# Last-row output correction: C's last row broadcast by DMA, end states transposed on the PE, weighted sum moved to the vector engine

A Trainium2 kernel in raw Bass, reviewed for correctness before it was run.

## The reference

~~~python
import numpy as np
import jax
import jax.numpy as jnp
def _softmax(x, axis=-1):
    return jax.nn.softmax(x, axis=axis)
def _gelu(x):
    return jax.nn.gelu(x, approximate=True)
def _silu(x):
    return jax.nn.silu(x)
def _sigmoid(x):
    return jax.nn.sigmoid(x)
def _layernorm(x, axis=-1, eps=1e-05):
    m = jnp.mean(x, axis=axis, keepdims=True)
    v = jnp.var(x, axis=axis, keepdims=True)
    return (x - m) / jnp.sqrt(v + eps)
def _scatter_add(tgt, idx, src, axis=0):
    return tgt.at[idx].add(src)
def _segment_sum(src, seg, n):
    return jax.ops.segment_sum(src, seg, n)
kernel_name = 'mk_seq_preln_d1_jaxref_r2_4bee9c'
def setup_inputs(seed: int=0):
    np.random.seed(seed)
    _w = jnp.asarray
    def _L0_attn_setup():
        import jax, jax.numpy as jnp
        import numpy as np
        D_MODEL = 512
        D_STATE = 16
        D_CONV = 4
        EXPAND = 2
        CHUNK = 128
        D_INNER = D_MODEL * EXPAND
        BATCH = 2
        SEQLEN = 1024
        EPS = 1e-10
        LOG_CLAMP = 80.0
        def _forward(x, in_proj_w, conv_w, conv_b, x_proj_w, dt_w, dt_b, A_log, D_param, out_proj_w):
            Bsz, Lseq, _ = x.shape
            xz = x @ in_proj_w.T
            xi, z = jnp.split(xz, 2, axis=-1)
            xt = jnp.transpose(xi, (0, 2, 1))
            xt = jax.lax.conv_general_dilated(xt, conv_w, window_strides=(1,), padding=[(D_CONV - 1, 0)], dimension_numbers=('NCH', 'OIH', 'NCH'), feature_group_count=D_INNER) + conv_b[None, :, None]
            xc = jax.nn.silu(jnp.transpose(xt, (0, 2, 1)))
            xp = xc @ x_proj_w.T
            delta = jax.nn.softplus(xp[..., 0:1] * dt_w[:, 0] + dt_b)
            Bp = xp[..., 1:D_STATE + 1]
            Cp = xp[..., D_STATE + 1:]
            A = -jnp.exp(A_log)
            n_chunks = Lseq // CHUNK
            def resh(t):
                return jnp.transpose(t.reshape(Bsz, n_chunks, CHUNK, t.shape[-1]), (1, 0, 2, 3))
            xs = (resh(xc), resh(delta), resh(Bp), resh(Cp))
            h0 = jnp.zeros((Bsz, D_INNER, D_STATE), x.dtype)
            def step(h, inp):
                x_c, d_c, B_c, C_c = inp
                A_bar = jnp.exp(d_c[..., None] * A)
                BX = d_c[..., None] * B_c[:, :, None, :] * x_c[..., None]
                log_A_cum = jnp.cumsum(jnp.log(jnp.maximum(A_bar, EPS)), axis=1)
                A_cum = jnp.exp(jnp.minimum(log_A_cum, LOG_CLAMP))
                A_cum_sh = jnp.concatenate([jnp.ones_like(A_cum[:, :1]), A_cum[:, :-1]], axis=1)
                wcum = jnp.cumsum(BX / jnp.maximum(A_cum_sh, EPS), axis=1)
                h_chunk = A_cum * wcum / jnp.maximum(A_bar, EPS) + h[:, None] * A_cum
                y_c = jnp.einsum('bls,blds->bld', C_c, h_chunk) + D_param * x_c
                return (h_chunk[:, -1], y_c)
            _, ys = jax.lax.scan(step, h0, xs)
            y = jnp.transpose(ys, (1, 0, 2, 3)).reshape(Bsz, Lseq, D_INNER)
            y = y * jax.nn.silu(z)
            return y @ out_proj_w.T
        key = jax.random.key(seed)
        ks = jax.random.split(key, 7)
        s = 0.02
        x = jax.random.normal(ks[0], (BATCH, SEQLEN, D_MODEL), jnp.float32)
        in_proj_w = jax.random.normal(ks[1], (2 * D_INNER, D_MODEL), jnp.float32) * s
        conv_w = jax.random.normal(ks[2], (D_INNER, 1, D_CONV), jnp.float32) * 0.2
        conv_b = jnp.zeros((D_INNER,), jnp.float32)
        x_proj_w = jax.random.normal(ks[3], (2 * D_STATE + 1, D_INNER), jnp.float32) * s
        dt_w = jax.random.normal(ks[4], (D_INNER, 1), jnp.float32)
        dt_b = jax.random.normal(ks[5], (D_INNER,), jnp.float32) * 0.1
        A_log = jnp.log(jnp.arange(1, D_STATE + 1, dtype=jnp.float32))
        D_param = jnp.ones((D_INNER,), jnp.float32)
        out_proj_w = jax.random.normal(ks[6], (D_MODEL, D_INNER), jnp.float32) * s
        return {'x': x, 'in_proj_w': in_proj_w, 'conv_w': conv_w, 'conv_b': conv_b, 'x_proj_w': x_proj_w, 'dt_w': dt_w, 'dt_b': dt_b, 'A_log': A_log, 'D_param': D_param, 'out_proj_w': out_proj_w}
    _L0_attn_in = _L0_attn_setup()
    def _L0_ffn_setup():
        import jax, jax.numpy as jnp
        import numpy as np
        INT8_MAX = 127.0
        def _absmax_scale(x, axes):
            amax = jnp.max(jnp.abs(x), axis=axes, keepdims=True)
            return jnp.maximum(amax, 1e-12) / INT8_MAX
        key = jax.random.key(seed)
        k1, k2 = jax.random.split(key)
        lhs = jax.random.normal(k1, (4, 4096, 512), dtype=jnp.float32)
        rhs = jax.random.normal(k2, (512, 512), dtype=jnp.float32)
        return {'lhs': lhs, 'rhs': rhs}
    _L0_ffn_in = _L0_ffn_setup()
    _d = {'L0_attn_x': _L0_attn_in['x'], 'L0_attn_in_proj_w': _L0_attn_in['in_proj_w'], 'L0_attn_conv_w': _L0_attn_in['conv_w'], 'L0_attn_conv_b': _L0_attn_in['conv_b'], 'L0_attn_x_proj_w': _L0_attn_in['x_proj_w'], 'L0_attn_dt_w': _L0_attn_in['dt_w'], 'L0_attn_dt_b': _L0_attn_in['dt_b'], 'L0_attn_A_log': _L0_attn_in['A_log'], 'L0_attn_D_param': _L0_attn_in['D_param'], 'L0_attn_out_proj_w': _L0_attn_in['out_proj_w'], 'L0_ffn_rhs': _L0_ffn_in['rhs']}
    _x0 = _d['L0_attn_x']
    _d['L0_attn_x'] = jax.random.normal(jax.random.fold_in(jax.random.key(seed), 1), (8, 1024, 512), dtype=_x0.dtype)
    del _x0
    return _d
def reference(L0_attn_x, L0_attn_in_proj_w, L0_attn_conv_w, L0_attn_conv_b, L0_attn_x_proj_w, L0_attn_dt_w, L0_attn_dt_b, L0_attn_A_log, L0_attn_D_param, L0_attn_out_proj_w, L0_ffn_rhs):
    def _L0_attn_ref(x, in_proj_w, conv_w, conv_b, x_proj_w, dt_w, dt_b, A_log, D_param, out_proj_w):
        import jax, jax.numpy as jnp
        import numpy as np
        D_MODEL = 512
        D_STATE = 16
        D_CONV = 4
        EXPAND = 2
        CHUNK = 128
        D_INNER = D_MODEL * EXPAND
        BATCH = 2
        SEQLEN = 1024
        EPS = 1e-10
        LOG_CLAMP = 80.0
        def _forward(x, in_proj_w, conv_w, conv_b, x_proj_w, dt_w, dt_b, A_log, D_param, out_proj_w):
            Bsz, Lseq, _ = x.shape
            xz = x @ in_proj_w.T
            xi, z = jnp.split(xz, 2, axis=-1)
            xt = jnp.transpose(xi, (0, 2, 1))
            xt = jax.lax.conv_general_dilated(xt, conv_w, window_strides=(1,), padding=[(D_CONV - 1, 0)], dimension_numbers=('NCH', 'OIH', 'NCH'), feature_group_count=D_INNER) + conv_b[None, :, None]
            xc = jax.nn.silu(jnp.transpose(xt, (0, 2, 1)))
            xp = xc @ x_proj_w.T
            delta = jax.nn.softplus(xp[..., 0:1] * dt_w[:, 0] + dt_b)
            Bp = xp[..., 1:D_STATE + 1]
            Cp = xp[..., D_STATE + 1:]
            A = -jnp.exp(A_log)
            n_chunks = Lseq // CHUNK
            def resh(t):
                return jnp.transpose(t.reshape(Bsz, n_chunks, CHUNK, t.shape[-1]), (1, 0, 2, 3))
            xs = (resh(xc), resh(delta), resh(Bp), resh(Cp))
            h0 = jnp.zeros((Bsz, D_INNER, D_STATE), x.dtype)
            def step(h, inp):
                x_c, d_c, B_c, C_c = inp
                A_bar = jnp.exp(d_c[..., None] * A)
                BX = d_c[..., None] * B_c[:, :, None, :] * x_c[..., None]
                log_A_cum = jnp.cumsum(jnp.log(jnp.maximum(A_bar, EPS)), axis=1)
                A_cum = jnp.exp(jnp.minimum(log_A_cum, LOG_CLAMP))
                A_cum_sh = jnp.concatenate([jnp.ones_like(A_cum[:, :1]), A_cum[:, :-1]], axis=1)
                wcum = jnp.cumsum(BX / jnp.maximum(A_cum_sh, EPS), axis=1)
                h_chunk = A_cum * wcum / jnp.maximum(A_bar, EPS) + h[:, None] * A_cum
                y_c = jnp.einsum('bls,blds->bld', C_c, h_chunk) + D_param * x_c
                return (h_chunk[:, -1], y_c)
            _, ys = jax.lax.scan(step, h0, xs)
            y = jnp.transpose(ys, (1, 0, 2, 3)).reshape(Bsz, Lseq, D_INNER)
            y = y * jax.nn.silu(z)
            return y @ out_proj_w.T
        return _forward(x, in_proj_w, conv_w, conv_b, x_proj_w, dt_w, dt_b, A_log, D_param, out_proj_w)
    def _L0_ffn_ref(lhs, rhs):
        import jax, jax.numpy as jnp
        import numpy as np
        INT8_MAX = 127.0
        def _absmax_scale(x, axes):
            amax = jnp.max(jnp.abs(x), axis=axes, keepdims=True)
            return jnp.maximum(amax, 1e-12) / INT8_MAX
        lhs_scale = _absmax_scale(lhs, (2,))
        rhs_scale = _absmax_scale(rhs, (0,))
        q_lhs = jnp.clip(jnp.round(lhs / lhs_scale), -INT8_MAX, INT8_MAX).astype(jnp.int8)
        q_rhs = jnp.clip(jnp.round(rhs / rhs_scale), -INT8_MAX, INT8_MAX).astype(jnp.int8)
        acc = jax.lax.dot_general(q_lhs, q_rhs, (((2,), (0,)), ((), ())), preferred_element_type=jnp.int32)
        return acc.astype(jnp.float32) * lhs_scale * rhs_scale
    x = L0_attn_x
    x = x + _L0_attn_ref(_layernorm(x, axis=-1), L0_attn_in_proj_w, L0_attn_conv_w, L0_attn_conv_b, L0_attn_x_proj_w, L0_attn_dt_w, L0_attn_dt_b, L0_attn_A_log, L0_attn_D_param, L0_attn_out_proj_w)
    x = x + _L0_ffn_ref(_layernorm(x, axis=-1), L0_ffn_rhs)
    return x
_drawn_inputs = setup_inputs
def setup_inputs(seed=0):
    import zlib
    import numpy as np
    out = dict(_drawn_inputs(seed))
    spreads = {'L0_attn_conv_b': (0.0, 0.587), 'L0_attn_D_param': (1.0, 0.6)}
    factors = {'L0_attn_in_proj_w': 2.889,
     'L0_attn_conv_w': 3.083,
     'L0_attn_x_proj_w': 8.0,
     'L0_attn_dt_w': 8.0,
     'L0_attn_dt_b': 8.0,
     'L0_attn_A_log': 8.0,
     'L0_attn_out_proj_w': 2.746,
     'L0_ffn_rhs': 3.433}
    for name, (base, spread) in spreads.items():
        noise = np.random.default_rng([zlib.crc32(name.encode()), seed]).standard_normal(out[name].shape)
        drawn = base * np.exp(spread * noise) if base else spread * noise
        out[name] = jnp.asarray(drawn.astype(out[name].dtype))
    for name, factor in factors.items():
        out[name] = (out[name] * factor).astype(out[name].dtype)
    return out
~~~

## The kernel before

This version passed the check below.

Parts that the change does not touch are left out, as marked.

~~~python
from contextlib import ExitStack
import numpy as np
import concourse.bass as bass
from concourse import mybir
F32 = mybir.dt.float32
BF16 = mybir.dt.bfloat16
I32 = mybir.dt.int32
ALU = mybir.AluOpType
ACT = mybir.ActivationFunctionType
AX = mybir.AxisListType
P = 128
BATCH, SEQ, D = 8, 1024, 512
DI = 1024
NS = 16
TAPS = 4
KD, KI = D // P, DI // P
HALF = 512
CHUNKS = SEQ // P
TILES = BATCH * CHUNKS
PAIRS = TILES // 2
PARITY_ROWS = TILES // 2 * P
NPROJ = 2 * NS + 1
NH = NS + 1
GATE_ROW = 16 * KI
FIRST_PARTS = 8
EPS = 1e-10
LN_EPS = float(np.log(np.float32(EPS)))
LN_TOP = -LN_EPS
NORM_EPS = 1e-5
INT8_MAX = 127.0
ROUND = 12582912.0
JOIN = 2.0 ** -5
_HALF_WIDTH = JOIN / (1.0 + 0.75 ** 0.5)
_A = 0.5 - 6.0 * _HALF_WIDTH ** 2 / 16.0
_B = 1.0 / 3.0 - 12.0 * 0.75 ** 0.5 * _HALF_WIDTH / 16.0
SQUARE_SCALE = _B ** 0.5
SQUARE_BIAS = -_A / (2.0 * SQUARE_SCALE)
SQUARE_ADD = 1.0 - SQUARE_BIAS ** 2
NORM_DVE = ("stats", "mean_var", "var_eps", "square", "refine", "rstd", "xn")
NORM_ACT = ("log", "guess", "xnT")
NORM_PE = ("xnT",)
FRONT_DVE = ("halo_in", "tap0a", "tap1a", "tap2a", "tap0b", "tap1b", "tap2b", "halo_out", "b_rows", "c_rows", "c_last", "dt_lin", "under", "poly",
             "log1p", "delta", "dx")
FRONT_ACT = ("xi0", "xi1", "xiT0", "tap3a", "xiT1", "tap3b", "z0", "xcT", "proj", "xc0", "abs", "exp", "over", "xc1",
             "square", "ln", "z1", "total0", "total1", "ct")
FRONT_PE = ("xi0", "xi1", "xiT0", "xiT1", "z0", "proj", "xc0", "xc1", "z1", "total0", "total1", "ct")
FRONT_POOL = ("skip",)
END_DVE = ("gate", "habs", "fixg", "flag", "fixed", "x2", "stats", "mean_var", "var_eps", "square", "refine", "rstd",
           "xn2", "amax", "scale", "inv", "scaled", "out")
END_ACT = ("yT0", "yT1", "log", "guess", "q_rounded", "q", "qT")
END_PE = ("hT", "yT0", "yT1", "flag", "attn", "qT", "ffn")
class Tile:
    def __init__(self, p, parity):
        self.p, self.parity = p, parity
# ... lines 55 to 61 left out
ROOM_POOL = (0, 1, 2, 3, 4, 5, 6, 7, 8, 9, 10, 11, 12, 13, 14, 15)
AFTER_FRONT = {5: "tap1a", 6: "tap0b", 7: "halo_out", 10: "dt_lin", 11: "under", 12: "log1p", 13: "delta", 14: "dx"}
EXP_AND_LN = "natural_log_exp_and_others"
# ... lines 65 to 75 left out
def mamba_block(nc, x, w_in, conv_w, conv_b, w_x, dt_w, dt_b, a_log, d_skip, w_out, rhs_t, out):
    with ExitStack() as ctx:
        def sb(name, shape, dt=F32):
            return ctx.enter_context(nc.sbuf_tensor(name, shape, dt))
        def ps(name, shape, dt=F32):
            return ctx.enter_context(nc.psum_tensor(name, shape, dt))
        def sem(name):
            return ctx.enter_context(nc.semaphore(name))
# ... lines 84 to 94 left out
        ident = sb("ident", [P, P])
        ident_bf = sb("ident_bf", [P, P], BF16)
        tri_before = sb("tri_before", [P, P])
        tri_upto = sb("tri_upto", [P, P])
        ones = sb("ones", [P, P])
        not_last = sb("not_last", [P, 1])
        last_marks = sb("last_marks", [P, NS])
        keep = sb("keep", [P, PAIRS])
        rq = sb("rq", [P, KD, D], BF16)
        rscale = sb("rscale", [P, D])
        rcol = sb("rcol", [P, KD])
        rinv = sb("rinv", [P, KD])
        curve = sb("curve", [P, 7])
# ... lines 108 to 114 left out
        xi = sb("xi", [P, DI])
        xiT = sb("xiT", [P, KI, TAPS - 1 + P])
        halo = [sb(f"halo{i}", [P, KI, TAPS - 1]) for i in range(2)]
        conv = sb("conv", [P, KI, P])
        xcT = sb("xcT", [P, KI, P])
        proj = sb("proj", [P, NPROJ])
        clast = sb("clast", [P, NS])
        gate = [sb(f"gate{i}", [P, DI]) for i in range(2)]
        crow = [sb(f"crow{i}", [P, NS]) for i in range(2)]
        brow = [sb(f"brow{i}", [P, NS]) for i in range(2)]
        ct = [sb(f"ct{i}", [NS, 2, P]) for i in range(2)]
        delta = [sb(f"delta{i}", [P, DI]) for i in range(2)]
        dx = [sb(f"dx{i}", [P, DI]) for i in range(2)]
        total = sb("total", [P, DI])
        ygT = sb("ygT", [P, KI, P])
        over = sb("over", [P, KI, P])
        step = [sb(f"step{i}", [P, DI]) for i in range(2)]
# ... lines 132 to 139 left out
        hmain = [hrows[i][32:32 + NS, :] for i in range(2)]
        hfirst = sb("hfirst", [P, DI])
        csel = sb("csel", [NS, P])
        xres = sb("xres", [P, D])
        hm = sb("hm", [P, 1])
        gate_last = sb("gate_last", [P, KI])
        fix_gated = sb("fix_gated", [P, KI])
        flag = sb("flag", [1, 2], I32)
        x2 = sb("x2", [P, D])
        xn2 = sb("xn2", [P, D])[:, :]
        estat = sb("estat", [P, 6])
        emv = sb("emv", [P, 2])
        esmall = sb("esmall", [P, 8])
# ... lines 153 to 168 left out
        state = ps("state", [P, DI])
        fbank = ps("fbank", [P, HALF])
        ebank = ps("ebank", [P, HALF])
        turned_all = cum[0][:, :].bitcast(BF16)
        blocks4 = fbank[:, :].rearrange("p (k t) -> p k t", t=P)
        eblocks4 = ebank[:, :].rearrange("p (k t) -> p k t", t=P)
        ends = ebank[:, 0:KI * NH].rearrange("p (k j) -> p k j", j=NH)
        conv_loaded = sem("conv_loaded")
        a_loaded = sem("a_loaded")
        win_loaded = [sem(f"win_loaded{i}") for i in range(3)]
        rhs_loaded = sem("rhs_loaded")
        proj_loaded = sem("proj_loaded")
        dt_loaded = sem("dt_loaded")
# ... lines 182 to 209 left out
        term_ready = sem("term_ready")
        added = sem("added")
        abar_ready = sem("abar_ready")
        gate_ready = sem("gate_ready")
        gate_row_loaded = sem("gate_row_loaded")
        carry_in = sem("carry_in")
        state_full = sem("state_full")
        last_saved = [sem(f"last_saved{i}") for i in range(2)]
        hend_copied = sem("hend_copied")
        hfirst_loaded = sem("hfirst_loaded")
        carry_logs = sem("carry_logs")
        carry_sums = sem("carry_sums")
        carry_decays = sem("carry_decays")
# ... lines 223 to 259 left out
        def _(sp):
# ... lines 261 to 280 left out
            def finish(t):
# ... lines 282 to 294 left out
                if earlier is not None:
                    wait(end_pe, at(END_PE, earlier, "hT"))
                    wait(hfirst_loaded, 16 * FIRST_PARTS * (t.n - 1))
                sp.dma_start(hend[t.parity], hmain[t.parity]).then_inc(hend_copied, 16)
            def load_first(t, part):
                earlier = t.shift(-2)
                if part == 0:
                    wait(hend_copied, 16 * (earlier.n + 1))
                    wait(carry_in, t.n)
                rows = P // FIRST_PARTS
                sp.dma_start(hfirst[part * rows:(part + 1) * rows, :],
                             hend[t.parity][0:1, :].unsqueeze(1).to_broadcast([1, rows, DI])).then_inc(hfirst_loaded, 16)
            def load_gate_row(t, part):
                prev = t.shift(-1)
                if part == 0:
                    wait(gate_ready, t.n + 1)
                if part == 0 and prev is not None:
                    wait(end_dve, at(END_DVE, prev, "fixg"))
                for k in (2 * part, 2 * part + 1):
                    sp.dma_start(gate_last[:, k:k + 1], gate[t.parity][P - 1:P, k * P:(k + 1) * P].unsqueeze(2))\
                        .then_inc(gate_row_loaded, 16)
            def body(t, more, more2):
                prev, nxt = t.shift(-1), t.shift(1)
                if prev is not None:
                    finish(prev)
                if more2:
                    load_x(t.shift(2))
                for s in range(NS - 1):
                    save_last(t, s)
                    if s == 3 and prev is not None and prev.shift(-1) is not None:
                        store(prev.shift(-1))
                    if s == 6 and prev is not None:
                        load_residual(prev)
                    if 2 <= s < 2 + FIRST_PARTS and prev is not None and more:
                        load_first(nxt, s - 2)
                    if s in (10, 11, 12, 13):
                        load_gate_row(t, s - 10)
            def start():
                w_rows = w_in.rearrange("(k p) e -> p k e", p=P)
                load_x(Tile(0, 0))
                sp.dma_start(neg_a[:, :], a_log.partition_broadcast(P)).then_inc(a_loaded, 16)
                sp.dma_start(win[:, :, 0:HALF], w_rows[:, :, 0:HALF]).then_inc(win_loaded[0], 16)
                sp.dma_start(win[:, :, HALF:DI], w_rows[:, :, HALF:DI]).then_inc(win_loaded[1], 16)
                sp.dma_start(cw[:, :, :], conv_w.rearrange("(k p) t -> p k t", p=P)).then_inc(conv_loaded, 16)
                sp.dma_start(cb[:, :], conv_b).then_inc(conv_loaded, 16)
                sp.dma_start(rhs_sb, rhs_t.rearrange("(k p) n -> p k n", p=P)).then_inc(rhs_loaded, 16)
                load_x(Tile(0, 1))
                sp.dma_start(win[:, :, DI:], w_rows[:, :, DI:]).then_inc(win_loaded[2], 16)
                sp.dma_start(wx[:, :, :], w_x.rearrange("(k p) j -> p k j", p=P)).then_inc(proj_loaded, 16)
                sp.dma_start(dtw[:, :], dt_w.partition_broadcast(P)).then_inc(dt_loaded, 16)
                sp.dma_start(dtb[:, :], dt_b.partition_broadcast(P)).then_inc(dt_loaded, 16)
                sp.dma_start(dskip[:, :], d_skip.partition_broadcast(P)).then_inc(skip_loaded, 16)
                sp.dma_start(wout[:, :, :], w_out.rearrange("(k p) n -> p k n", p=P)).then_inc(wout_loaded, 16)
            def end(t):
                finish(t)
# ... lines 350 to 352 left out
            whole(sp, start, body, end)
            sp.wait_ge(out_stored, 16 * TILES)
        @block.gpsimd
        def _(pool):
            nc.gpsimd.memset(flag[:, :], 0)
            nc.gpsimd.memset(ones[:, :], 1.0)
            nc.gpsimd.memset(ident[:, :], 0.0)
            nc.gpsimd.memset(hfirst[:, :], 0.0)
            nc.gpsimd.memset(last_marks[:, :], 0.0)
            for column, value in ((square_bias, SQUARE_BIAS), (below, -JOIN), (above, 1.0 + JOIN), (ln_join, 0.0),
                                  (round_up, ROUND), (round_back, -ROUND), (ln_top, LN_TOP)):
                nc.gpsimd.memset(column, value)
            for h in halo:
                nc.gpsimd.memset(h[:, :, :], 0.0)
            for h in hrows:
                nc.gpsimd.memset(h[:, :], 0.0)
            nc.gpsimd.memset(keep[:, :], 1.0).then_inc(consts_pool, 1)
            pool.wait_ge(consts_pool, 1)
            nc.gpsimd.memset(keep[:, 0:PAIRS:CHUNKS], 0.0)
            nc.gpsimd.affine_select(out=ident[:, :], in_=ident[:, :], compare_op=ALU.not_equal, fill=1.0, base=0,
                                    pattern=[[-1, P]], channel_multiplier=1)
            nc.gpsimd.affine_select(out=tri_before[:, :], in_=ones[:, :], compare_op=ALU.is_gt, fill=0.0, base=0,
                                    pattern=[[1, P]], channel_multiplier=-1)
            nc.gpsimd.affine_select(out=tri_upto[:, :], in_=ones[:, :], compare_op=ALU.is_ge, fill=0.0, base=0,
                                    pattern=[[1, P]], channel_multiplier=-1)
            nc.gpsimd.affine_select(out=last_marks[:, :], in_=last_marks[:, :], compare_op=ALU.not_equal, fill=1.0, base=NH - P,
                                    pattern=[[-1, NS]], channel_multiplier=1).then_inc(consts_pool, 1)
            pool.wait_ge(consts_pool, 2)
            nc.gpsimd.affine_select(out=last_marks[:, :], in_=last_marks[:, :], compare_op=ALU.not_equal, fill=-1.0, base=1 - P,
                                    pattern=[[0, NS]], channel_multiplier=1).then_inc(consts_pool, 1)
            pool.wait_ge(consts_pool, 3)
            def skip(t):
                earlier = t.shift(-2)
                pool.wait_ge(front_act, at(FRONT_ACT, t, "xc1"))
                if earlier is not None:
                    pool.wait_ge(end_dve, at(END_DVE, earlier, "gate"))
                if t.shift(-1) is None:
                    pool.wait_ge(skip_loaded, 16)
                pool.wait_ge(front_dve, at(FRONT_DVE, t, "poly"))
                stand(pool)
                nc.gpsimd.tensor_tensor(acc[t.parity][:, :], xc[:, :], dskip[:, :], ALU.mult).then_inc(front_pool, 1)
            def limit_step(t, s):
                if s == 0 and t.shift(-1) is None:
                    pool.wait_ge(limit_ready, 3)
                if s == 0:
                    pool.wait_ge(front_dve, at(FRONT_DVE, t, "delta"))
                user, old = before(t, s, 2)
                if user is not None:
# ... lines 401 to 493 left out
        def _(act):
# ... lines 495 to 552 left out
            def front_gate(t, h):
                earlier = t.shift(-2)
                if earlier is not None:
                    act.wait_ge(end_dve, at(END_DVE, earlier, "gate"))
                    act.wait_ge(gate_row_loaded, GATE_ROW * (t.n - 1))
                evacuate(t, f"z{h}", gate[t.parity][:, h * HALF:(h + 1) * HALF])
            def gate_silu(t):
                act.wait_ge(front_act, at(FRONT_ACT, t, "z1"))
                nc.scalar.activation(gate[t.parity][:, :], gate[t.parity][:, :], ACT.Silu).then_inc(gate_ready, 1)
            def front_xcT(t):
                prev = t.shift(-1)
                act.wait_ge(front_dve, at(FRONT_DVE, t, "tap2b"))
                if prev is not None and prev.shift(-1) is not None:
                    act.wait_ge(end_pe, at(END_PE, prev.shift(-1), "yT1"))
                if prev is not None:
                    act.wait_ge(state_full, prev.n + 1)
                nc.scalar.activation(xcT[:, :, :], conv[:, :, :], ACT.Silu).then_inc(front_act, 1)
            def front_proj(t):
                prev = t.shift(-1)
                if prev is not None:
                    act.wait_ge(front_dve, at(FRONT_DVE, prev, "dt_lin"))
                evacuate(t, "proj", proj[:, :], fbank[:, 0:NPROJ])
            def front_abs(t):
                act.wait_ge(front_dve, at(FRONT_DVE, t, "dt_lin"))
                nc.scalar.activation(dt_y[:, :], dt_lin, ACT.Abs).then_inc(front_act, 1)
            def front_exp(t):
                act.wait_ge(front_act, at(FRONT_ACT, t, "abs"))
                nc.scalar.activation(dt_y[:, :], dt_y[:, :], ACT.Exp, scale=-1.0).then_inc(front_act, 1)
            def front_over(t):
                act.wait_ge(front_act, at(FRONT_ACT, t, "exp"))
                nc.scalar.activation(dt_over, dt_y[:, :], ACT.Relu, bias=below).then_inc(front_act, 1)
            def front_log(t):
                act.wait_ge(front_act, at(FRONT_ACT, t, "over"))
                nc.scalar.activation(dt_over, dt_over, ACT.Ln, bias=above).then_inc(front_act, 1)
            def front_square(t):
                earlier = t.shift(-2)
                act.wait_ge(front_dve, at(FRONT_DVE, t, "under"))
                if earlier is not None:
                    act.wait_ge(end_dve, at(END_DVE, earlier, "gate"))
                nc.scalar.activation(acc[t.parity][:, :], dt_y[:, :], ACT.Square, bias=square_bias, scale=SQUARE_SCALE)\
                    .then_inc(front_act, 1)
            def front_xc(t, h):
                act.wait_ge(front_dve, at(FRONT_DVE, t, "halo_out"))
                evacuate(t, f"xc{h}", xc[:, h * HALF:(h + 1) * HALF])
            def front_ct(t):
                earlier = t.shift(-2)
                if earlier is not None:
                    act.wait_ge(end_pe, at(END_PE, earlier, "hT"))
                    act.wait_ge(carry_logs, carry_at(earlier))
                evacuate(t, "ct", ct[t.parity][:, :, :], fbank[0:NS, 0:2 * P].rearrange("s (a t) -> s a t", a=2))
            def front_total(t, h):
                prev = t.shift(-1)
                if prev is not None:
                    act.wait_ge(growth_ready, slot_at(prev, NS - 1))
                evacuate(t, f"total{h}", total[:, h * HALF:(h + 1) * HALF], (fbank, ebank)[h][:, :])
            def decay_once(t):
                act.wait_ge(step_ready, slot_at(t, 0))
                act.wait_ge(front_pe, at(FRONT_PE, t, "xc1"))
                nc.scalar.activation(abar, step[0][:, :], ACT.Exp, scale=neg_a[:, 0:1]).then_inc(abar_ready, 1)
            def end_yT(t, h):
                act.wait_ge(end_pe, at(END_PE, t, f"yT{h}"))
                nc.scalar.activation(ygT[:, 4 * h:4 * h + 4, :], ebank[:, :].rearrange("p (k t) -> p k t", t=P),
                                     ACT.Copy).then_inc(end_act, 1)
            def end_guess(t):
                guess_rstd(t, esmall, (end_dve, end_act), (END_DVE, END_ACT))
            def end_q(t):
                act.wait_ge(end_dve, at(END_DVE, t, "inv"))
                nc.scalar.activation(xn2, xn2, ACT.Identity, bias=round_up, scale=esmall[:, 7:8]).then_inc(end_act, 1)
                act.wait_ge(end_act, at(END_ACT, t, "q_rounded"))
                nc.scalar.activation(q_bf[:, :], xn2, ACT.Identity, bias=round_back).then_inc(end_act, 1)
            def end_qT(t):
# ... lines 624 to 765 left out
                end_guess(t)
                end_q(t)
                end_qT(t)
            whole(act, start, body, end)
        @block.tensor
        def _(pe):
            pe.wait_ge(consts_pool, 3)
            def consts_turned():
                pe.wait_ge(consts_dve, 5)
                for k in range(KD):
                    for j in range(KD):
                        last = nc.tensor.transpose(turned_all[:, k * D + j * P:k * D + (j + 1) * P],
                                                   rq_rows[:, j, k * P:(k + 1) * P], ident_bf[:, :])
# ... lines 779 to 784 left out
            def front_free(t, name):
                k = FRONT_PE.index(name)
                if k > 0:
                    pe.wait_ge(front_act, at(FRONT_ACT, t, FRONT_PE[k - 1]))
                elif t.shift(-1) is not None:
                    pe.wait_ge(front_act, at(FRONT_ACT, t.shift(-1), "ct"))
            def turn4(src, bank=fbank):
                for j in range(4):
                    last = nc.tensor.transpose(bank[:, j * P:(j + 1) * P], src(j), ident[:, :])
# ... lines 794 to 802 left out
            def front_in(t, name, col, part):
# ... lines 804 to 811 left out
                if part == 1:
                    last.then_inc(front_pe, 1)
            def front_xiT(t, h):
                front_free(t, f"xiT{h}")
                turn4(lambda j: xi[:, (4 * h + j) * P:(4 * h + j + 1) * P]).then_inc(front_pe, 1)
            def front_proj(t):
                pe.wait_ge(front_act, at(FRONT_ACT, t, "xcT"))
                if t.shift(-1) is None:
                    pe.wait_ge(proj_loaded, 16)
                front_free(t, "proj")
                for k in range(KI):
                    last = nc.tensor.matmul(fbank[:, 0:NPROJ], xcT[:, k, :], wx[:, k, :], start=(k == 0), stop=(k == KI - 1))
                last.then_inc(front_pe, 1)
            def front_xc(t, h):
                front_free(t, f"xc{h}")
                turn4(lambda j: xcT[:, 4 * h + j, :]).then_inc(front_pe, 1)
            def front_ct(t):
                front_free(t, "ct")
                pe.wait_ge(front_dve, at(FRONT_DVE, t, "c_last"))
                nc.tensor.transpose(fbank[0:NS, 0:P], crow[t.parity][:, :], ident[:, :])
                nc.tensor.transpose(fbank[0:NS, P:2 * P], clast[:, :], ident[:, :]).then_inc(front_pe, 1)
            def front_total(t, h):
                earlier = t.shift(-2)
                pe.wait_ge(front_dve, at(FRONT_DVE, t, "delta"))
                if h == 1 and t.shift(-1) is None:
                    pe.wait_ge(consts_act, 4)
                if h == 0:
                    front_free(t, "total0")
                elif earlier is not None:
                    pe.wait_ge(end_dve, at(END_DVE, earlier, "x2"))
                nc.tensor.matmul((fbank, ebank)[h][:, :], tri_before[:, :], delta[t.parity][:, h * HALF:(h + 1) * HALF],
                                 start=True, stop=True).then_inc(front_pe, 1)
            emptied = {"hT": (end_dve, END_DVE, "fixg"), "flag": (end_dve, END_DVE, "flag"), "yT0": (end_act, END_ACT, "yT0"),
                       "yT1": (end_act, END_ACT, "yT1"), "attn": (end_dve, END_DVE, "x2"),
                       "qT": (end_act, END_ACT, "qT"), "ffn": (end_dve, END_DVE, "scaled")}
            def end_free(t, name):
                k = END_PE.index(name)
                tile = t if k > 0 else t.shift(-1)
                if tile is not None:
                    s, steps, step_name = emptied[END_PE[k - 1]]
                    pe.wait_ge(s, at(steps, tile, step_name))
            def end_hT(t):
                pe.wait_ge(hend_copied, 16 * (t.n + 1))
                if t.shift(-1) is None:
                    pe.wait_ge(norm_act, at(NORM_ACT, t.shift(2), "xnT"))
                end_free(t, "hT")
                stand(pe)
                for k in range(KI):
                    last = nc.tensor.matmul(ends[:, k, :], hend[t.parity][:, k * P:(k + 1) * P], ct[t.parity][:, 1, P - NH:],
                                            start=True, stop=True)
                last.then_inc(end_pe, 1)
            def end_flag(t):
                end_free(t, "flag")
                nc.tensor.matmul(ebank[0:1, 0:1], hm[:, 0:1], ones[:, 0:1], start=True, stop=True).then_inc(end_pe, 1)
            def end_yT(t, h):
                pe.wait_ge(end_dve, at(END_DVE, t, "gate"))
                end_free(t, f"yT{h}")
                for j in range(4):
                    last = nc.tensor.transpose(ebank[:, j * P:(j + 1) * P], yg[:, (4 * h + j) * P:(4 * h + j + 1) * P], ident[:, :])
                last.then_inc(end_pe, 1)
            def end_attn(t, part):
                if part == 0 and t.shift(-1) is None:
                    pe.wait_ge(wout_loaded, 16)
                if part == 0:
                    pe.wait_ge(end_dve, at(END_DVE, t, "fixed"))
                    end_free(t, "attn")
                for k in (2 * part, 2 * part + 1):
# ... lines 879 to 1023 left out
            whole(pe, start, body, end)
        @block.vector
        def _(dve):
            def done(ins, s, value):
                ins.then_inc(s, 1)
                dve.wait_ge(s, value)
            dve.wait_ge(consts_pool, 3)
            nc.vector.tensor_copy(ident_bf[:, :], ident[:, :])
            nc.vector.tensor_scalar(not_last[:, :], ident[:, P - 1:P], -1.0, 1.0, ALU.mult, ALU.add)
            def consts_a():
                dve.wait_ge(consts_act, 2)
                nc.vector.tensor_scalar(neg_a[:, :], pos_a[:, :], -1.0, None, ALU.mult).then_inc(limit_ready, 1)
                done(nc.vector.reciprocal(limit[:, :], pos_a[:, :]), limit_ready, 2)
                nc.vector.tensor_scalar(limit[:, :], limit[:, :], -LN_EPS, None, ALU.mult).then_inc(limit_ready, 1)
            def consts_rhs():
                dve.wait_ge(rhs_loaded, 16)
# ... lines 1040 to 1044 left out
                done(last, consts_dve, 4)
                nc.vector.tensor_scalar(rq_rows, rhs_sb, -ROUND, None, ALU.add).then_inc(consts_dve, 1)
                for j in range(KD):
                    nc.vector.tensor_scalar(rdiags[j], ident[:, :], rcol[:, j:j + 1], None, ALU.mult).then_inc(consts_dve, 1)
            def moments(t, src, stats, mv, small, s, steps):
                done(nc.vector.bn_stats(stats[:, :], src), s, at(steps, t, "stats"))
                stand(dve)
# ... lines 1052 to 1090 left out
            def front_halo_out(t):
                dve.wait_ge(front_act, at(FRONT_ACT, t, "xiT1"))
                nc.vector.tensor_copy(halo[t.parity][:, :, :], xiT[:, :, P:]).then_inc(front_dve, 1)
            def front_rows(t):
                prev, earlier = t.shift(-1), t.shift(-2)
                dve.wait_ge(front_act, at(FRONT_ACT, t, "proj"))
                if earlier is not None:
                    dve.wait_ge(term_ready, slot_at(earlier, NS - 1))
                if prev is not None:
                    dve.wait_ge(front_pe, at(FRONT_PE, prev, "ct"))
                nc.vector.tensor_copy(brow[t.parity][:, :], proj[:, 1:1 + NS]).then_inc(front_dve, 1)
                last_row = ident[:, P - 1:P]
                c = proj[:, 1 + NS:NPROJ]
                nc.vector.scalar_tensor_tensor(out=crow[t.parity][:, :], in0=c, scalar=not_last[:, :],
                                               in1=last_row.to_broadcast([P, NS]), op0=ALU.mult, op1=ALU.add).then_inc(front_dve, 1)
                nc.vector.scalar_tensor_tensor(out=clast[:, :], in0=c, scalar=last_row, in1=last_marks[:, :],
                                               op0=ALU.mult, op1=ALU.add).then_inc(front_dve, 1)
            def front_dt(t):
                dve.wait_ge(front_act, at(FRONT_ACT, t, "xcT"))
                if t.shift(-1) is None:
                    dve.wait_ge(dt_loaded, 32)
                nc.vector.scalar_tensor_tensor(out=dt_lin, in0=dtw[:, :], scalar=proj[:, 0:1], in1=dtb[:, :],
                                               op0=ALU.mult, op1=ALU.add).then_inc(front_dve, 1)
            def front_under(t):
                dve.wait_ge(front_act, at(FRONT_ACT, t, "over"))
                nc.vector.tensor_scalar(dt_y[:, :], dt_y[:, :], JOIN, None, ALU.min).then_inc(front_dve, 1)
            def front_log1p(t):
                dve.wait_ge(front_act, at(FRONT_ACT, t, "square"))
                done(nc.vector.scalar_tensor_tensor(out=dt_y[:, :], in0=acc[t.parity][:, :], scalar=SQUARE_ADD, in1=dt_y[:, :],
                                                    op0=ALU.add, op1=ALU.mult), front_dve, at(FRONT_DVE, t, "poly"))
                dve.wait_ge(front_act, at(FRONT_ACT, t, "ln"))
                nc.vector.scalar_tensor_tensor(out=dt_y[:, :], in0=dt_over, scalar=ln_join, in1=dt_y[:, :], op0=ALU.subtract,
                                               op1=ALU.add).then_inc(front_dve, 1)
            def front_delta(t):
                earlier = t.shift(-2)
                dve.wait_ge(front_dve, at(FRONT_DVE, t, "log1p"))
                if earlier is not None:
                    dve.wait_ge(step_ready, slot_at(earlier, NS - 1))
# ... lines 1129 to 1132 left out
            def front_dx(t):
                earlier = t.shift(-2)
                dve.wait_ge(front_act, at(FRONT_ACT, t, "xc1"))
                dve.wait_ge(front_dve, at(FRONT_DVE, t, "delta"))
                if earlier is not None:
                    dve.wait_ge(source_ready, slot_at(earlier, NS - 1))
                nc.vector.tensor_tensor(dx[t.parity][:, :], delta[t.parity][:, :], xc[:, :], ALU.mult).then_inc(front_dve, 1)
            def carry_first(t):
                dve.wait_ge(abar_ready, t.n + 1)
                if t.shift(-2) is not None:
                    dve.wait_ge(hfirst_loaded, 16 * FIRST_PARTS * (t.n - 1))
                nc.vector.scalar_tensor_tensor(out=abar, in0=abar, scalar=keep[:, bass.ds(t.p, 1)], in1=hfirst[:, :],
                                               op0=ALU.mult, op1=ALU.mult).then_inc(carry_in, 1)
            def end_gate(t):
                dve.wait_ge(added, slot_at(t, NS - 1))
                dve.wait_ge(carry_added, carry_at(t))
                dve.wait_ge(gate_ready, t.n + 1)
                nc.vector.tensor_tensor(yg, acc[t.parity][:, :], gate[t.parity][:, :], ALU.mult).then_inc(end_dve, 1)
            def end_h(t):
                dve.wait_ge(end_pe, at(END_PE, t, "hT"))
                dve.wait_ge(gate_row_loaded, GATE_ROW * (t.n + 1))
                nc.vector.tensor_reduce(hm[:, 0:1], ends[:, :, 1:NS], AX.XY, ALU.max, apply_absolute_value=True).then_inc(end_dve, 1)
                nc.vector.tensor_tensor(fix_gated[:, :], ends[:, :, NS], gate_last[:, :], ALU.mult).then_inc(end_dve, 1)
            def end_fixed(t):
                dve.wait_ge(end_act, at(END_ACT, t, "yT1"))
                dve.wait_ge(end_dve, at(END_DVE, t, "fixg"))
                nc.vector.tensor_tensor(ygT[:, :, P - 1], ygT[:, :, P - 1], fix_gated[:, :], ALU.add).then_inc(end_dve, 1)
            def end_flag(t):
                dve.wait_ge(carry_added, carry_at(t))
                dve.wait_ge(carry_decays, carry_at(t))
                dve.wait_ge(carry_saved, 16 * carry_at(t))
                dve.wait_ge(carry_products, carry_at(t))
                dve.wait_ge(end_pe, at(END_PE, t, "flag"))
                after = keep[0:1, bass.ds(t.p + 1, 1)] if not (isinstance(t.p, int) and t.p == PAIRS - 1) else keep[0:1, 0:1]
                nc.vector.tensor_scalar(flag[0:1, t.parity:t.parity + 1], ebank[0:1, 0:1], after, 0.0, ALU.mult, ALU.is_gt)\
                    .then_inc(end_dve, 1)
            def end_x2(t):
                dve.wait_ge(end_pe, at(END_PE, t, "attn"))
                dve.wait_ge(residual_loaded, 16 * (t.n + 1))
                nc.vector.tensor_tensor(x2[:, :], ebank[:, :], xres[:, :], ALU.add).then_inc(end_dve, 1)
            def end_moments(t):
                dve.wait_ge(end_dve, at(END_DVE, t, "x2"))
# ... lines 1175 to 1203 left out
            def term_of(t, s):
# ... lines 1205 to 1213 left out
                nc.vector.scalar_tensor_tensor(out=term[s % 2][:, :], in0=state[:, :], scalar=crow[t.parity][:, s:s + 1],
                                               in1=decay[s % 4][:, :], op0=ALU.mult, op1=ALU.mult).then_inc(term_ready, 1)
            def add(t, s):
                sums = acc[t.parity][:, :]
                if s == 0:
# ... lines 1219 to 1221 left out
                dve.wait_ge(term_ready, slot_at(t, s))
                nc.vector.tensor_tensor(sums, sums, term[s % 2][:, :], ALU.add).then_inc(added, 1)
            def finish(t):
                with dve.If(other_carries(dve, t)):
                    for s in range(1, NS):
                        if s > 1:
                            dve.wait_ge(carry_added, carry_at(t, s - 1))
                            dve.wait_ge(carry_saved, 16 * carry_at(t, s - 1))
                            dve.wait_ge(carry_products, carry_at(t, s - 1))
                        stand(dve)
                        nc.vector.tensor_scalar(csel[:, :], ct[t.parity][:, 0, :], ident[0:NS, s:s + 1],
                                                keep[0:NS, bass.ds(t.p, 1)], ALU.mult, ALU.mult)
                        nc.vector.tensor_scalar(carried[:, :], delta[t.parity][:, :], neg_a[:, s:s + 1], LN_EPS,
                                                ALU.mult, ALU.max).then_inc(carry_logs, 1)
                        dve.wait_ge(carry_products, carry_at(t, s))
                        stand(dve)
                        nc.vector.tensor_tensor(carried[:, :], state[:, :], carried[:, :], ALU.mult).then_inc(carry_terms, 1)
                with dve.Else():
                    skip_carries(dve, t, carry_logs)
# ... lines 1241 to 1343 left out
def kernel(L0_attn_x, L0_attn_in_proj_w, L0_attn_conv_w, L0_attn_conv_b, L0_attn_x_proj_w, L0_attn_dt_w,
# ... lines 1345 to 1364 left out
    args = [nc.dram_tensor(name, a.shape, F32, kind="ExternalInput").ap() for name, a in arrays.items()]
    out = nc.dram_tensor("out_x", (BATCH * SEQ, D), F32, kind="ExternalOutput").ap()
# ... lines 1367 to 1370 left out
~~~

## The change

Row 127 of each tile is computed with C replaced by 1 so that its terms can be saved as the end state, and a correction `sum_s (C_s - 1) * h_s` is added afterwards. The correction used to come from an extra column of the `ends` matmul, built through `clast`, `last_marks` and a second half of `ct`. Now the SP queue broadcasts the last row of C from `proj` into a double-buffered `c_end`, and the PE only transposes `hend` into `ends`. The vector engine forms `(c_end - 1) * ends`, sums over the states and gates the result, which removes one vector instruction and one transpose from the front of every tile.

~~~diff
--- before.py
+++ after.py
@@ -19,9 +19,8 @@
 TILES = BATCH * CHUNKS
 PAIRS = TILES // 2
 PARITY_ROWS = TILES // 2 * P
 NPROJ = 2 * NS + 1
-NH = NS + 1
 GATE_ROW = 16 * KI
 FIRST_PARTS = 8
 EPS = 1e-10
 LN_EPS = float(np.log(np.float32(EPS)))
@@ -38,15 +37,15 @@
 SQUARE_ADD = 1.0 - SQUARE_BIAS ** 2
 NORM_DVE = ("stats", "mean_var", "var_eps", "square", "refine", "rstd", "xn")
 NORM_ACT = ("log", "guess", "xnT")
 NORM_PE = ("xnT",)
-FRONT_DVE = ("halo_in", "tap0a", "tap1a", "tap2a", "tap0b", "tap1b", "tap2b", "halo_out", "b_rows", "c_rows", "c_last", "dt_lin", "under", "poly",
+FRONT_DVE = ("halo_in", "tap0a", "tap1a", "tap2a", "tap0b", "tap1b", "tap2b", "halo_out", "b_rows", "c_rows", "dt_lin", "under", "poly",
              "log1p", "delta", "dx")
 FRONT_ACT = ("xi0", "xi1", "xiT0", "tap3a", "xiT1", "tap3b", "z0", "xcT", "proj", "xc0", "abs", "exp", "over", "xc1",
              "square", "ln", "z1", "total0", "total1", "ct")
 FRONT_PE = ("xi0", "xi1", "xiT0", "xiT1", "z0", "proj", "xc0", "xc1", "z1", "total0", "total1", "ct")
 FRONT_POOL = ("skip",)
-END_DVE = ("gate", "habs", "fixg", "flag", "fixed", "x2", "stats", "mean_var", "var_eps", "square", "refine", "rstd",
+END_DVE = ("gate", "habs", "fix_parts", "fix_sum", "fixg", "flag", "fixed", "x2", "stats", "mean_var", "var_eps", "square", "refine", "rstd",
            "xn2", "amax", "scale", "inv", "scaled", "out")
 END_ACT = ("yT0", "yT1", "log", "guess", "q_rounded", "q", "qT")
 END_PE = ("hT", "yT0", "yT1", "flag", "attn", "qT", "ffn")
 class Tile:
@@ -97,9 +96,8 @@
         tri_before = sb("tri_before", [P, P])
         tri_upto = sb("tri_upto", [P, P])
         ones = sb("ones", [P, P])
         not_last = sb("not_last", [P, 1])
-        last_marks = sb("last_marks", [P, NS])
         keep = sb("keep", [P, PAIRS])
         rq = sb("rq", [P, KD, D], BF16)
         rscale = sb("rscale", [P, D])
         rcol = sb("rcol", [P, KD])
@@ -117,13 +115,13 @@
         halo = [sb(f"halo{i}", [P, KI, TAPS - 1]) for i in range(2)]
         conv = sb("conv", [P, KI, P])
         xcT = sb("xcT", [P, KI, P])
         proj = sb("proj", [P, NPROJ])
-        clast = sb("clast", [P, NS])
+        c_end = [sb(f"c_end{i}", [P, NS]) for i in range(2)]
         gate = [sb(f"gate{i}", [P, DI]) for i in range(2)]
         crow = [sb(f"crow{i}", [P, NS]) for i in range(2)]
         brow = [sb(f"brow{i}", [P, NS]) for i in range(2)]
-        ct = [sb(f"ct{i}", [NS, 2, P]) for i in range(2)]
+        ct = [sb(f"ct{i}", [NS, P]) for i in range(2)]
         delta = [sb(f"delta{i}", [P, DI]) for i in range(2)]
         dx = [sb(f"dx{i}", [P, DI]) for i in range(2)]
         total = sb("total", [P, DI])
         ygT = sb("ygT", [P, KI, P])
@@ -142,8 +140,10 @@
         csel = sb("csel", [NS, P])
         xres = sb("xres", [P, D])
         hm = sb("hm", [P, 1])
         gate_last = sb("gate_last", [P, KI])
+        fix_parts = sb("fix_parts", [P, KI, NS])
+        fix_sum = sb("fix_sum", [P, KI])
         fix_gated = sb("fix_gated", [P, KI])
         flag = sb("flag", [1, 2], I32)
         x2 = sb("x2", [P, D])
         xn2 = sb("xn2", [P, D])[:, :]
@@ -171,9 +171,9 @@
         ebank = ps("ebank", [P, HALF])
         turned_all = cum[0][:, :].bitcast(BF16)
         blocks4 = fbank[:, :].rearrange("p (k t) -> p k t", t=P)
         eblocks4 = ebank[:, :].rearrange("p (k t) -> p k t", t=P)
-        ends = ebank[:, 0:KI * NH].rearrange("p (k j) -> p k j", j=NH)
+        ends = ebank[:, 0:KI * NS].rearrange("p (k j) -> p k j", j=NS)
         conv_loaded = sem("conv_loaded")
         a_loaded = sem("a_loaded")
         win_loaded = [sem(f"win_loaded{i}") for i in range(3)]
         rhs_loaded = sem("rhs_loaded")
@@ -212,8 +212,9 @@
         abar_ready = sem("abar_ready")
         gate_ready = sem("gate_ready")
         gate_row_loaded = sem("gate_row_loaded")
         carry_in = sem("carry_in")
+        c_end_loaded = sem("c_end_loaded")
         state_full = sem("state_full")
         last_saved = [sem(f"last_saved{i}") for i in range(2)]
         hend_copied = sem("hend_copied")
         hfirst_loaded = sem("hfirst_loaded")
@@ -312,10 +313,18 @@
                     wait(end_dve, at(END_DVE, prev, "fixg"))
                 for k in (2 * part, 2 * part + 1):
                     sp.dma_start(gate_last[:, k:k + 1], gate[t.parity][P - 1:P, k * P:(k + 1) * P].unsqueeze(2))\
                         .then_inc(gate_row_loaded, 16)
+            def load_c_end(t):
+                wait(front_act, at(FRONT_ACT, t, "proj"))
+                if t.shift(-2) is not None:
+                    wait(end_dve, at(END_DVE, t.shift(-2), "fix_parts"))
+                sp.dma_start(c_end[t.parity][:, :],
+                             proj[P - 1:P, 1 + NS:NPROJ].unsqueeze(1).to_broadcast([1, P, NS])).then_inc(c_end_loaded, 16)
             def body(t, more, more2):
                 prev, nxt = t.shift(-1), t.shift(1)
+                if prev is None:
+                    load_c_end(t)
                 if prev is not None:
                     finish(prev)
                 if more2:
                     load_x(t.shift(2))
@@ -326,8 +335,10 @@
                     if s == 6 and prev is not None:
                         load_residual(prev)
                     if 2 <= s < 2 + FIRST_PARTS and prev is not None and more:
                         load_first(nxt, s - 2)
+                    if s == 9 and more:
+                        load_c_end(nxt)
                     if s in (10, 11, 12, 13):
                         load_gate_row(t, s - 10)
             def start():
                 w_rows = w_in.rearrange("(k p) e -> p k e", p=P)
@@ -357,9 +368,8 @@
             nc.gpsimd.memset(flag[:, :], 0)
             nc.gpsimd.memset(ones[:, :], 1.0)
             nc.gpsimd.memset(ident[:, :], 0.0)
             nc.gpsimd.memset(hfirst[:, :], 0.0)
-            nc.gpsimd.memset(last_marks[:, :], 0.0)
             for column, value in ((square_bias, SQUARE_BIAS), (below, -JOIN), (above, 1.0 + JOIN), (ln_join, 0.0),
                                   (round_up, ROUND), (round_back, -ROUND), (ln_top, LN_TOP)):
                 nc.gpsimd.memset(column, value)
             for h in halo:
@@ -373,15 +383,10 @@
                                     pattern=[[-1, P]], channel_multiplier=1)
             nc.gpsimd.affine_select(out=tri_before[:, :], in_=ones[:, :], compare_op=ALU.is_gt, fill=0.0, base=0,
                                     pattern=[[1, P]], channel_multiplier=-1)
             nc.gpsimd.affine_select(out=tri_upto[:, :], in_=ones[:, :], compare_op=ALU.is_ge, fill=0.0, base=0,
-                                    pattern=[[1, P]], channel_multiplier=-1)
-            nc.gpsimd.affine_select(out=last_marks[:, :], in_=last_marks[:, :], compare_op=ALU.not_equal, fill=1.0, base=NH - P,
-                                    pattern=[[-1, NS]], channel_multiplier=1).then_inc(consts_pool, 1)
+                                    pattern=[[1, P]], channel_multiplier=-1).then_inc(consts_pool, 1)
             pool.wait_ge(consts_pool, 2)
-            nc.gpsimd.affine_select(out=last_marks[:, :], in_=last_marks[:, :], compare_op=ALU.not_equal, fill=-1.0, base=1 - P,
-                                    pattern=[[0, NS]], channel_multiplier=1).then_inc(consts_pool, 1)
-            pool.wait_ge(consts_pool, 3)
             def skip(t):
                 earlier = t.shift(-2)
                 pool.wait_ge(front_act, at(FRONT_ACT, t, "xc1"))
                 if earlier is not None:
@@ -570,8 +575,9 @@
             def front_proj(t):
                 prev = t.shift(-1)
                 if prev is not None:
                     act.wait_ge(front_dve, at(FRONT_DVE, prev, "dt_lin"))
+                    act.wait_ge(c_end_loaded, 16 * t.n)
                 evacuate(t, "proj", proj[:, :], fbank[:, 0:NPROJ])
             def front_abs(t):
                 act.wait_ge(front_dve, at(FRONT_DVE, t, "dt_lin"))
                 nc.scalar.activation(dt_y[:, :], dt_lin, ACT.Abs).then_inc(front_act, 1)
@@ -596,11 +602,10 @@
                 evacuate(t, f"xc{h}", xc[:, h * HALF:(h + 1) * HALF])
             def front_ct(t):
                 earlier = t.shift(-2)
                 if earlier is not None:
-                    act.wait_ge(end_pe, at(END_PE, earlier, "hT"))
                     act.wait_ge(carry_logs, carry_at(earlier))
-                evacuate(t, "ct", ct[t.parity][:, :, :], fbank[0:NS, 0:2 * P].rearrange("s (a t) -> s a t", a=2))
+                evacuate(t, "ct", ct[t.parity][:, :], fbank[0:NS, 0:P])
             def front_total(t, h):
                 prev = t.shift(-1)
                 if prev is not None:
                     act.wait_ge(growth_ready, slot_at(prev, NS - 1))
@@ -768,9 +773,9 @@
                 end_qT(t)
             whole(act, start, body, end)
         @block.tensor
         def _(pe):
-            pe.wait_ge(consts_pool, 3)
+            pe.wait_ge(consts_pool, 2)
             def consts_turned():
                 pe.wait_ge(consts_dve, 5)
                 for k in range(KD):
                     for j in range(KD):
@@ -826,11 +831,10 @@
                 front_free(t, f"xc{h}")
                 turn4(lambda j: xcT[:, 4 * h + j, :]).then_inc(front_pe, 1)
             def front_ct(t):
                 front_free(t, "ct")
-                pe.wait_ge(front_dve, at(FRONT_DVE, t, "c_last"))
-                nc.tensor.transpose(fbank[0:NS, 0:P], crow[t.parity][:, :], ident[:, :])
-                nc.tensor.transpose(fbank[0:NS, P:2 * P], clast[:, :], ident[:, :]).then_inc(front_pe, 1)
+                pe.wait_ge(front_dve, at(FRONT_DVE, t, "c_rows"))
+                nc.tensor.transpose(fbank[0:NS, 0:P], crow[t.parity][:, :], ident[:, :]).then_inc(front_pe, 1)
             def front_total(t, h):
                 earlier = t.shift(-2)
                 pe.wait_ge(front_dve, at(FRONT_DVE, t, "delta"))
                 if h == 1 and t.shift(-1) is None:
@@ -840,9 +844,9 @@
                 elif earlier is not None:
                     pe.wait_ge(end_dve, at(END_DVE, earlier, "x2"))
                 nc.tensor.matmul((fbank, ebank)[h][:, :], tri_before[:, :], delta[t.parity][:, h * HALF:(h + 1) * HALF],
                                  start=True, stop=True).then_inc(front_pe, 1)
-            emptied = {"hT": (end_dve, END_DVE, "fixg"), "flag": (end_dve, END_DVE, "flag"), "yT0": (end_act, END_ACT, "yT0"),
+            emptied = {"hT": (end_dve, END_DVE, "fix_parts"), "flag": (end_dve, END_DVE, "flag"), "yT0": (end_act, END_ACT, "yT0"),
                        "yT1": (end_act, END_ACT, "yT1"), "attn": (end_dve, END_DVE, "x2"),
                        "qT": (end_act, END_ACT, "qT"), "ffn": (end_dve, END_DVE, "scaled")}
             def end_free(t, name):
                 k = END_PE.index(name)
@@ -856,10 +860,9 @@
                     pe.wait_ge(norm_act, at(NORM_ACT, t.shift(2), "xnT"))
                 end_free(t, "hT")
                 stand(pe)
                 for k in range(KI):
-                    last = nc.tensor.matmul(ends[:, k, :], hend[t.parity][:, k * P:(k + 1) * P], ct[t.parity][:, 1, P - NH:],
-                                            start=True, stop=True)
+                    last = nc.tensor.transpose(ends[:, k, :], hend[t.parity][:, k * P:(k + 1) * P], ident[0:NS, 0:NS])
                 last.then_inc(end_pe, 1)
             def end_flag(t):
                 end_free(t, "flag")
                 nc.tensor.matmul(ebank[0:1, 0:1], hm[:, 0:1], ones[:, 0:1], start=True, stop=True).then_inc(end_pe, 1)
@@ -1026,9 +1029,9 @@
         def _(dve):
             def done(ins, s, value):
                 ins.then_inc(s, 1)
                 dve.wait_ge(s, value)
-            dve.wait_ge(consts_pool, 3)
+            dve.wait_ge(consts_pool, 2)
             nc.vector.tensor_copy(ident_bf[:, :], ident[:, :])
             nc.vector.tensor_scalar(not_last[:, :], ident[:, P - 1:P], -1.0, 1.0, ALU.mult, ALU.add)
             def consts_a():
                 dve.wait_ge(consts_act, 2)
@@ -1102,10 +1105,8 @@
                 last_row = ident[:, P - 1:P]
                 c = proj[:, 1 + NS:NPROJ]
                 nc.vector.scalar_tensor_tensor(out=crow[t.parity][:, :], in0=c, scalar=not_last[:, :],
                                                in1=last_row.to_broadcast([P, NS]), op0=ALU.mult, op1=ALU.add).then_inc(front_dve, 1)
-                nc.vector.scalar_tensor_tensor(out=clast[:, :], in0=c, scalar=last_row, in1=last_marks[:, :],
-                                               op0=ALU.mult, op1=ALU.add).then_inc(front_dve, 1)
             def front_dt(t):
                 dve.wait_ge(front_act, at(FRONT_ACT, t, "xcT"))
                 if t.shift(-1) is None:
                     dve.wait_ge(dt_loaded, 32)
@@ -1150,10 +1151,17 @@
                 nc.vector.tensor_tensor(yg, acc[t.parity][:, :], gate[t.parity][:, :], ALU.mult).then_inc(end_dve, 1)
             def end_h(t):
                 dve.wait_ge(end_pe, at(END_PE, t, "hT"))
                 dve.wait_ge(gate_row_loaded, GATE_ROW * (t.n + 1))
+                dve.wait_ge(c_end_loaded, 16 * (t.n + 1))
                 nc.vector.tensor_reduce(hm[:, 0:1], ends[:, :, 1:NS], AX.XY, ALU.max, apply_absolute_value=True).then_inc(end_dve, 1)
-                nc.vector.tensor_tensor(fix_gated[:, :], ends[:, :, NS], gate_last[:, :], ALU.mult).then_inc(end_dve, 1)
+                nc.vector.scalar_tensor_tensor(out=fix_parts[:, :, :],
+                                               in0=c_end[t.parity][:, :].unsqueeze(1).to_broadcast([P, KI, NS]),
+                                               scalar=-1.0, in1=ends, op0=ALU.add, op1=ALU.mult).then_inc(end_dve, 1)
+                dve.wait_ge(end_dve, at(END_DVE, t, "fix_parts"))
+                done(nc.vector.tensor_reduce(fix_sum[:, :], fix_parts[:, :, :], AX.X, ALU.add),
+                     end_dve, at(END_DVE, t, "fix_sum"))
+                nc.vector.tensor_tensor(fix_gated[:, :], fix_sum[:, :], gate_last[:, :], ALU.mult).then_inc(end_dve, 1)
             def end_fixed(t):
                 dve.wait_ge(end_act, at(END_ACT, t, "yT1"))
                 dve.wait_ge(end_dve, at(END_DVE, t, "fixg"))
                 nc.vector.tensor_tensor(ygT[:, :, P - 1], ygT[:, :, P - 1], fix_gated[:, :], ALU.add).then_inc(end_dve, 1)
@@ -1228,9 +1236,9 @@
                             dve.wait_ge(carry_added, carry_at(t, s - 1))
                             dve.wait_ge(carry_saved, 16 * carry_at(t, s - 1))
                             dve.wait_ge(carry_products, carry_at(t, s - 1))
                         stand(dve)
-                        nc.vector.tensor_scalar(csel[:, :], ct[t.parity][:, 0, :], ident[0:NS, s:s + 1],
+                        nc.vector.tensor_scalar(csel[:, :], ct[t.parity][:, :], ident[0:NS, s:s + 1],
                                                 keep[0:NS, bass.ds(t.p, 1)], ALU.mult, ALU.mult)
                         nc.vector.tensor_scalar(carried[:, :], delta[t.parity][:, :], neg_a[:, s:s + 1], LN_EPS,
                                                 ALU.mult, ALU.max).then_inc(carry_logs, 1)
                         dve.wait_ge(carry_products, carry_at(t, s))
~~~

## The check

The check is the build for the chip, then a run in the instruction-level simulator with its race detector on. The run must end, and the outputs must be finite and agree with the reference within bounds. The ways it can end:

A. it passes
B. a data race: two accesses to the same memory (SBUF, PSUM or DRAM) that nothing orders, a PSUM bank conflict among them
C. a semaphore race: a wait that different increments can meet, or an increment or clear that is not ordered with a wait and can change what the wait sees
D. deadlock or hang: instructions wait on each other for ever, whether the build finds the cycle, the simulator stops, or the run times out
E. NaN or inf turns up in an output or on the way
F. wrong values: finite, but they differ from the reference by more than the check allows
G. a read of memory that was never written or still holds another tile's data, or an access out of bounds
H. the build refuses the kernel: no space, an operand or instruction that the hardware rules do not allow, or a check of the builder such as low-precision accumulation
I. the chip stops the program with an error

## The review, before the run

**Algebra.** Old `clast` held an identity block in rows 111 to 126 and `c - 1` in row 127, so `ends[:, k, 16]` was the sum over s of `(c - 1) * h`. The new `scalar=-1.0, in1=ends, op0=ALU.add, op1=ALU.mult` followed by an `AX.X` add gives the same sum in fp32. `habs` still reads columns 1 to 15.

**`c_end` and `proj`.**
- RAW: the DMA waits for `at(FRONT_ACT, t, "proj")`. Vector waits for `c_end_loaded, 16 * (t.n + 1)`.
- WAR on single-buffered `proj`: ACT adds `act.wait_ge(c_end_loaded, 16 * t.n)`, so loads 0 to n-1 are complete before tile n overwrites it.
- WAR on `c_end[parity]`: SP waits for `fix_parts` of `t.shift(-2)`, its only reader.
- Counts: one load for tile 0, then `load_c_end(nxt)` in each body with `more`, so 64 loads and a final value of 1024.
- Load n+1 needs `proj` of n+1, which needs load n complete. Only one load is in flight, so partial increments of two DMAs cannot mix.

**SP order and deadlock (least trusted place).** `load_c_end(nxt)` sits after `save_last(t, 9)` and holds back `save_last(t, 10)` until `proj` of t+1.
- `proj(t+1)` needs `xcT(t+1)`, hence `tap2b(t+1)`, `yT1(t-1)` and `state_full` of t. It also needs load t, issued in body t-1.
- The `z0(t+1)` gate-row wait covers tiles up to t-1 only.
- ACT, PE or vector could close a cycle only if slot work needing `save_last(t, 10)` stood before `proj(t+1)` in their order. `AFTER_FRONT` has `10: "dt_lin"`, which places `proj(t+1)` by about slot 10. With saved terms two deep, save 10 should first matter at slot 12. The slot code itself is not shown.
- For tile 0 the wait stands before `load_x` of tile 2. All that `proj(0)` visibly needs is queued in `start()`.

**`ebank`.** `ends` shrinks from 136 to 128 columns. `emptied["hT"]` is now `fix_parts`, the last reader of `ends`, since `fix_sum` reads only SBUF. `habs` increments earlier, so the PE's later read of `hm` stays covered.

**Vector chain.** `fix_parts` to `fix_sum` has an explicit wait, and `fix_sum` to `fixg` goes through `done`. `end_fixed` still waits for `fixg`, and so does the `gate_last` reload. `END_DVE` gains two names and two increments in matching order; `FRONT_DVE` loses one of each.

**`ct`.** The PE no longer reads it for the end states, so dropping ACT's wait for `hT` is sound. Its remaining shown reader, `csel`, is covered by `carry_logs`. `front_ct` waits for `c_rows`, the only row it now transposes. `hend` reuse still waits for `hT`.

**Constants.** Pool increments `consts_pool` twice, and the shown PE and vector waits fall from 3 to 2. `ident`, both triangles and `keep` precede the second increment. A left-out wait for 3 would hang; none is shown.

**Legality.** The transpose takes [16,128] with `ident[0:NS, 0:NS]` to [128,16], fp32, all from partition 0. `fix_parts` has one PSUM input and one SBUF input, within the one-PSUM-input limit of the Trainium skill's "PSUM — Partial Sum Buffer". The broadcast DMA has the form of `load_first`, with the source partition in dim 0. SBUF use falls by about 480 bytes per partition, and one semaphore is added.

**Uninitialised reads.** All 16 rows of `hend`, all of `c_end`, and all 128 columns of `ends` are written before use.

Chances: A 87%, B 3%, C 1%, D 4%, E 0.5%, F 2%, G 0.5%, H 2%, I 0%.
Forecast: A.

## The result

The version passed the check. It also gave the right result on a Trainium2 chip.

## Why

**`proj` under the DMA.** The broadcast makes SP a new reader of single-buffered `proj`. The old guard, `act.wait_ge(front_dve, at(FRONT_DVE, prev, "dt_lin"))`, covers only the vector engine's reads. The added `act.wait_ge(c_end_loaded, 16 * t.n)` makes ACT wait for loads 0 to n-1 before it writes tile n's `proj`. Without that line, no wait on `c_end_loaded` would order the overwrite after the DMA's read. The same line keeps one load in flight: load n waits for `proj` of n, which waited for load n-1. So a value of 16·(n+1) cannot be made up of parts of two loads. There are 64 loads, and the semaphore ends at 1024.

**`c_end`.** Each parity buffer is refilled only after `wait(end_dve, at(END_DVE, t.shift(-2), "fix_parts"))`. `fix_parts` is the one instruction that reads it. By itself a wait on `habs` would not cover that read, since `habs` comes before `fix_parts` in `end_h`. Here the wait for `proj` gives the same order a second time: `xcT` of t waits for `yT1` of t-2, which the PE issues behind its wait for `fix_parts` of t-2.

**`ends` in `ebank`.** The PE writes `yT0` into the same bank next. `emptied["hT"]` names `fix_parts`, the last read of `ends`; `fix_sum` reads SBUF. Naming `habs` there would have let the transpose overwrite the bank during the read. The eight transposes fill columns 0 to 127, and nothing accumulates across them.

**SP order.** At s = 9 of a middle tile the queue holds `save_last(t, 9)`, `load_first(nxt, 7)` and `load_c_end(nxt)`. The gate rows of t come after these, at s = 10 to 13. So the gate rows of t sit behind a wait for `proj(t+1)`. In `FRONT_ACT`, `z0` stands before `proj`, and `front_gate` of t+1 waits for `GATE_ROW * (t.n - 1)` with its own number, which is tiles 0 to t-1. Those rows were queued in earlier bodies. A wait one tile higher would have closed a cycle: `z0(t+1)` on the gate rows of t, these behind `load_c_end(t+1)`, and that on `proj(t+1)`, which follows `z0(t+1)`.

**Counts.** `FRONT_DVE` goes from 17 names to 16, and one incrementing instruction is removed. `END_DVE` goes from 18 to 20, and `fix_parts` and `fix_sum` each add an increment, in the order of the names. Leaving `c_last` in the tuple would have made waits ask for more increments than are made, from the first tile's `dt_lin` on. Pool now increments `consts_pool` twice. A left-out wait for 3 would have hung, so the completed run rules out one that executes.

**Vector chain.** `fix_parts` to `fix_sum` and `fix_sum` to `fixg` are read-after-write pairs on one engine. The first has an explicit `dve.wait_ge`, the second goes through `done`. The Trainium skill's "VectorE: DVE Perf Modes" says that the drain between two vector instructions does not make such a pair safe, and names a semaphore as one remedy.

**Numbers.** The old column 16 was the dot product of `hend` with `c - 1`. The new code forms the same products in fp32 and sums 16 of them.

**Not settled.** The slot code and `state_full`'s increment are left out, so why `save_last(t, 10)` can stand behind `proj(t+1)` is supported by the passing run and not by a full trace. All the slips described above are not run.

## On a chip

The chip run shown gave the right result, so what stays open is other timings: how long a broadcast takes to land on a loaded chip is not shown by either run. The code makes the order independent of that time, through full-count waits on `c_end_loaded` with one load in flight; the Trainium skill's "DMA: Bandwidth & Descriptors" says that only the full count means the data has landed.

## The review in hindsight

The forecast was right. The deciding step was following the new reader of `proj` in both directions: the DMA waits for `proj`, and ACT's `16 * t.n` holds back the overwrite. From that line the review also drew the one-load-in-flight property, which closes the question of mixed increments.

The review put its least trust in the SP order and closed the visible edges with tile numbers, the gate-row count up to t-1 among them. One part rested on inference: "With saved terms two deep, save 10 should first matter at slot 12", together with the reading of `AFTER_FRONT`. The review said that the slot code was not shown and kept 4% for a deadlock, so this is a stated limit. The left-out `consts_pool` waits were handled the same way, and the run closed them.

## What to carry to other kernels

When a DMA becomes a new reader of a single-buffered tile, look for the wait that holds the tile's next writer until the DMA's full count; waits on the earlier readers do not by themselves cover it. When a DMA is put into an in-order queue, list what stands behind it and check that nothing its wait depends on is among them, with the tile numbers written out. When the last reader of a PSUM bank or buffer changes, check that each release names the new last reader and that the step tuples match the increments one for one.
